# A change to a kernel

A Trainium2 kernel in Tile. Each change is traced through the code before it is run; then its result is given, and at the end why.

## The inputs

From the reference program:

~~~python
kernel_name = 'mk_conv_seq_d2_conv_nchw64_a5f704'
~~~

The reference program's inputs, by name, type and shape:

~~~text
x: float32 [8, 64, 64, 64]
L0_conv_wq: float32 [64, 64]
L0_conv_bq: float32 [64]
L0_conv_wk: float32 [64, 64]
L0_conv_bk: float32 [64]
L0_conv_wv: float32 [64, 64]
L0_conv_bv: float32 [64]
L1_conv_move1: float32 [1, 64, 1, 1]
L1_conv_w1: float32 [64, 64, 1, 1]
L1_conv_cb1: float32 [64]
L1_conv_gamma1: float32 [64]
L1_conv_beta1: float32 [64]
L1_conv_rm1: float32 [64]
L1_conv_rv1: float32 [64]
L1_conv_move3: float32 [1, 64, 1, 1]
L1_conv_w3: float32 [64, 64, 3, 3]
L1_conv_cb3: float32 [64]
L1_conv_gamma3: float32 [64]
L1_conv_beta3: float32 [64]
L1_conv_rm3: float32 [64]
L1_conv_rv3: float32 [64]
L1_conv_move5: float32 [1, 64, 1, 1]
L1_conv_w5: float32 [64, 64, 5, 5]
L1_conv_cb5: float32 [64]
L1_conv_gamma5: float32 [64]
L1_conv_beta5: float32 [64]
L1_conv_rm5: float32 [64]
L1_conv_rv5: float32 [64]
L1_conv_gw: float32 [64, 16]
L1_conv_gb: float32 [64]
~~~

## The kernel

This version passes the check below. Parts that the changes do not touch are left out, as marked.

~~~python
from contextlib import ExitStack
import concourse.bass as bass
import concourse.tile as tile
from concourse import mybir
from concourse._compat import with_exitstack
from concourse.masks import make_identity
F32 = mybir.dt.float32
BF16 = mybir.dt.bfloat16
I32 = mybir.dt.int32
AF = mybir.ActivationFunctionType
ALU = mybir.AluOpType
AX = mybir.AxisListType
PSUM = bass.MemoryType.PSUM
P = 128
C = 64
HH = 64
N = HH * HH
KS = (1, 3, 5)
QB = 512
NQ = N // QB
NK = N // P
ROWS = QB // HH
SPLIT = [slice(0, 224), slice(224, QB)]
H = C
# ... lines 25 to 28 left out
PARTS = ((slice(0, 384), 1), (slice(384, QB), 4))
LOW, HIGH = 1e-20, 1e20
@with_exitstack
def conv_seq_kernel(ctx, tc, x, wqv, wk, wv, w1, w3, w5, wtap, gw, out):
# ... lines 33 to 35 left out
    of = out.rearrange("b c h w -> (b c) (h w)")
    img = [slice(0, C), slice(C, P)]
    cp = ctx.enter_context(tc.tile_pool(name="const", bufs=1))
# ... lines 39 to 41 left out
    fp = ctx.enter_context(tc.tile_pool(name="fp", bufs=1))
    sm = ctx.enter_context(tc.tile_pool(name="small", bufs=2))
    dp = ctx.enter_context(tc.tile_pool(name="dram", bufs=2, space=bass.MemoryType.DRAM))
    ps_s = ctx.enter_context(tc.tile_pool(name="ps_s", bufs=2, space=PSUM))
    ps_a = ctx.enter_context(tc.tile_pool(name="ps_a", bufs=1, space=PSUM))
    ps_m = ctx.enter_context(tc.tile_pool(name="ps_m", bufs=2, space=PSUM))
    def m_tile(name):
        return ps_m.tile([P, QB], F32, tag="m", name=name)
    def x_tile(name):
        return xp.tile([P, N], F32, tag="x", name=f"x_{name}")
    def load_x(name, rows, queues=(nc.sync,)):
        xt = x_tile(name)
        for c in range(4):
            cols = bass.ts(c, N // 4)
# ... lines 56 to 82 left out
    ones = cp.tile([P, P], F32, tag="ones", name="ones")
    nc.vector.memset(ones, 1.0)
    ident = cp.tile([P, P], F32, tag="ident", name="ident")
    make_identity(nc, ident)
# ... lines 87 to 112 left out
    bv2 = cp.tile([P, 1], F32, tag="bv2", name="bv2")
    ngb = cp.tile([P, 1], F32, tag="ngb", name="ngb")
    inv = cp.tile([P, 3], F32, tag="inv", name="inv")
    def warm(n):
        t = m_tile("warm")
        for _ in range(n):
            nc.tensor.matmul(t[:, 0:P], ones, ones, start=True, stop=True)
    def projection():
        t = m_tile("mm_p")
        nc.tensor.matmul(t[:, 0:P], wq_s, wk_s, start=True, stop=True)
        nc.vector.tensor_copy(mm, t[:, 0:P])
    def key_bias():
        t = m_tile("kb_p")
        nc.tensor.matmul(t[:, 0:1], wk_s, bq_s, start=True, stop=True)
        nc.vector.tensor_copy(kb, t[:, 0:1])
    def vectors():
        nc.vector.tensor_scalar(inv, rv, BN_EPS, None, ALU.add)
        nc.vector.tensor_scalar(bv2, bv_s, 2.0, None, ALU.mult)
        nc.vector.tensor_scalar(ngb, gb_s, -1.0, None, ALU.mult)
        nc.scalar.activation(inv, inv, AF.Sqrt)
        nc.scalar.activation(lim[:, 2:3], ones[:, 0:1], AF.Exp)
    sf = cp.tile([P, 3], F32, tag="sf", name="sf")
    nm = cp.tile([P, 3], F32, tag="nm", name="nm")
    def weight_mean(n):
        one = slice(n, n + 1)
        nc.vector.tensor_reduce(nm[:, one], w_all[:, taps[n]], AX.X, ALU.add, negate=True)
        nc.vector.tensor_scalar(nm[:, one], nm[:, one], 1.0 / (C * KS[n] ** 2), None, ALU.mult)
    def weight_scale(n):
        one = slice(n, n + 1)
        nc.vector.tensor_reduce(
            sf[:, one], w_all[:, taps[n]], AX.X, ALU.add, apply_absolute_value=True
        )
        nc.vector.tensor_scalar(sf[:, one], sf[:, one], 1.0 / (C * KS[n] ** 2), None, ALU.mult)
# ... lines 146 to 149 left out
    def norms():
        nc.vector.reciprocal(inv, inv)
        nc.vector.tensor_tensor(inv, inv, gamma, ALU.mult)
        nc.vector.tensor_tensor(scale, inv, sf, ALU.mult)
        for i, (n, f) in enumerate(((1, 1 / 24), (2, 1 / 360), (2, 1 / 45))):
            nc.vector.tensor_scalar(frac[:, i : i + 1], scale[:, n : n + 1], f, None, ALU.mult)
        nc.vector.tensor_tensor(sh3, cb, rm, ALU.subtract)
        nc.vector.tensor_tensor(sh3, sh3, inv, ALU.mult)
        nc.vector.tensor_tensor(sh3, sh3, beta, ALU.add)
        nc.vector.tensor_reduce(shift, sh3, AX.X, ALU.add)
    diag = cp.tile([C, 3, C], F32, tag="diag", name="diag")
    nmb = cp.tile([P, 3, C], F32, tag="nmb", name="nmb")
    def mean_rows():
        for n in range(3):
            nc.vector.tensor_scalar(diag[:, n, :], ident[0:C, 0:C], nm[0:C, n : n + 1], None, ALU.mult)
    def mean_rows_out():
        pm = m_tile("nmb_p")
        nc.tensor.matmul(
            pm[:, 0 : 3 * C], ones[0:C, :], diag.rearrange("p n c -> p (n c)"), start=True, stop=True
        )
        nc.vector.tensor_copy(nmb, pm[:, 0 : 3 * C].rearrange("p (n c) -> p n c", c=C))
# ... lines 171 to 180 left out
        at = FIRST[k // 2] + k * r
        return wt[:, at : at + k, :].rearrange("p k c -> p (k c)")
    def weight_combinations(k):
# ... lines 184 to 186 left out
        def ones_():
# ... lines 188 to 193 left out
            if k == 5:
                ts(w[:, 0:2, :], w[:, 0:2, :], 5.0, None, ALU.mult)
        def twos(i, g):
            stt(e, g[k - 1], 4.0, g[k - 3], ALU.mult, ALU.add)
            if k == 5:
                stt(e, e, 4.0, g[0], ALU.mult, ALU.add)
                stt(o, g[3], 4.0, g[1], ALU.mult, ALU.add)
            for f in (2.0, -2.0):
                stt(w[:, i, :], o if k == 5 else g[1], f, e, ALU.mult, ALU.add)
                i += 1
        def ends():
            ts(e, g[0], 15.0 if k == 5 else 1.0, None, ALU.mult)
            ts(o, g[k - 1], -15.0 if k == 5 else 4.0, None, ALU.mult)
        steps = [ones_, lambda: twos(2, g)]
        if k == 5:
            steps.append(lambda: twos(4, g[::-1]))
        return steps + [ends]
    class Pair:
        def __init__(self, name, xt):
            self.name, self.x = name, xt
            self.xs = sm.tile([P, 8], F32, tag="xs", name=f"xs_{name}")
            self.q, self.x2, self.s, self.y1, self.acc, self.o = {}, {}, {}, {}, {}, {}
            self.sides = []
            self.es, self.r, self.joint, self.sc, self.gap, self.t = {}, {}, None, None, None, None
        def tile(self, pool, tag, i, shape=(P, QB), dtype=F32):
            return pool.tile(list(shape), dtype, tag=tag, name=f"{tag}_{self.name}_{i}")
        def mean_part(self, c, cols, scalar=False):
            if scalar:
                junk = sm.tile([P, N // 4], BF16, tag="cl", name=f"mean_{self.name}_{c}")
                nc.scalar.activation(
                    junk[:, 0 : cols.stop - cols.start],
                    self.x[:, cols],
                    AF.Identity,
                    accum_out=self.xs[:, c : c + 1],
                )
            else:
                nc.vector.tensor_reduce(self.xs[:, c : c + 1], self.x[:, cols], AX.X, ALU.add)
        def mean_sum(self, parts=4):
            self.xm = self.tile(sm, "xm", 0, (P, 1))
            nc.vector.tensor_reduce(self.xm, self.xs[:, 0:parts], AX.X, ALU.add)
        def mean_scores(self):
            self.pm = m_tile(f"pm_{self.name}")
            for b in range(2):
                nc.tensor.matmul(
                    self.pm[img[b], 0:1], mm[img[b], img[b]], self.xm[img[b]], start=True, stop=True
                )
# ... lines 240 to 245 stand in the diff
            self.v = self.tile(xp, "v", 0, (P, NK, P))
            wx = self.wx = self.tile(sm, "wx", 0, (P, C + 2))
            for b in range(2):
                nc.vector.tensor_copy(wx[img[b], 0:C], wv_s[img[b], img[b]])
# ... lines 250 to 255 stand in the diff
            nc.vector.tensor_copy(q[img[0]], self.pq[0][img[0]])
            nc.scalar.copy(q[img[1]], self.pq[1][img[1]])
        def early_values(self):
            pv = self.pv = acc_banks(f"pv_{self.name}_e")
            for i in range(4):
                for h in range(2):
                    for b in range(2):
                        nc.tensor.matmul(
                            pv[b][img[h], i * C : (i + 1) * C],
                            self.x[img[b], bass.ds(i * P + h * H, H)],
                            self.wx[img[b], 0:C],
                            start=True,
                            stop=True,
                        )
        def early_values_out(self):
            for b in range(2):
# ... lines 272 to 294 stand in the diff
            for b in range(2):
                nc.scalar.activation(
                    e[:, b, :], ps[:, b, :], AF.Exp, scale=1.0 / 8.0, bias=self.add[:, b, j, 1:2]
                )
            return e
        def early_unary(self):
            self.eu = self.tile(sm, "eu", 0, (P, 2, NK))
            nc.scalar.activation(self.eu[:, :, 0:4], self.add[:, :, :, 0], AF.Exp)
        def mean_to_queries(self, qb):
            q = self.q[qb]
            nc.vector.tensor_scalar(q, q, self.mx, None, ALU.subtract)
        def values(self, g, unary=True):
            pv = ps_s.tile([P, 2, QB], F32, tag="s", name=f"pv_{self.name}_{g}")
            w = C + 1
            for i in range(4):
                for h in range(2):
                    for b in range(2):
                        nc.tensor.matmul(
                            pv[img[h], b, i * w : (i + 1) * w],
                            self.x[img[b], bass.ds((4 * g + i) * P + h * H, H)],
                            self.wx[img[b], 0:w],
                            start=True,
                            stop=True,
                        )
            pvv = pv[:, :, 0 : 4 * w].rearrange("p b (t c) -> p b t c", c=w)
            nc.scalar.copy(
                self.v[:, 4 * g : 4 * g + 4, :].rearrange("p t (b c) -> p b t c", b=2),
                pvv[:, :, :, 0:C],
            )
            if unary:
                if g == 0:
                    self.eu = self.tile(sm, "eu", 0, (P, 2, NK))
                nc.scalar.activation(
                    self.eu[:, :, 4 * g : 4 * g + 4], pvv[:, :, :, C], AF.Exp
                )
        def unary_part(self, g):
            t = self.tile(sm, "cl", g)
            tv = t.rearrange("p (t b c) -> p b t c", b=2, c=C)
            nc.vector.tensor_tensor(
                tv,
                self.v[:, 4 * g : 4 * g + 4, :].rearrange("p t (b c) -> p b t c", b=2),
                self.eu[:, :, 4 * g : 4 * g + 4].unsqueeze(3).broadcast_to([P, 2, 4, C]),
                ALU.mult,
            )
            if g == 0:
                self.vu = t
            else:
                if g == 1:
                    old, self.vu = self.vu, self.tile(fp, "vu", 0)
                else:
                    old = self.vu
                nc.vector.tensor_tensor(self.vu, old, t, ALU.add)
        def unary_sum(self):
            for w in (2 * P, P):
# ... lines 349 to 369 stand in the diff
            for b in range(2):
                nc.vector.tensor_scalar(wu[img[b], img[b]], ones[img[b], 0:C], u[img[b]], None, ALU.mult)
            us = self.tile(sm, "us", 0, (P, NQ))
            ux = self.tile(sm, "ux", 0, (P, NQ))
            um = self.tile(sm, "um", 0, (P, NQ))
            def logits(nb, again):
                pu = m_tile(f"pu_{self.name}_{nb}_{again}")
                nc.tensor.matmul(pu, wu, self.x[:, bass.ts(nb, QB)], start=True, stop=True)
                return pu
            for nb in range(NQ):
                nc.vector.tensor_reduce(um[:, nb : nb + 1], logits(nb, 0), AX.X, ALU.max)
            top = self.tile(sm, "top", 0, (P, 1))
            nc.vector.tensor_reduce(top, um, AX.X, ALU.max, negate=True)
            for nb in range(NQ):
                one = slice(nb, nb + 1)
                eu = self.tile(sm, "cl", f"e{nb}")
                nc.scalar.activation(eu, logits(nb, 1), AF.Exp, bias=top, accum_out=us[:, one])
                nc.vector.scalar_tensor_tensor(
                    eu, eu, 1.0, self.x[:, bass.ts(nb, QB)], ALU.mult, ALU.mult, accum_out=ux[:, one]
                )
            su = self.tile(sm, "su", 1, (P, 1))
            xu = self.tile(sm, "xu", 0, (P, 1))
            nc.vector.tensor_reduce(su, us, AX.X, ALU.add)
            nc.vector.tensor_reduce(xu, ux, AX.X, ALU.add)
            nc.vector.reciprocal(su, su)
            nc.vector.tensor_tensor(xu, xu, su, ALU.mult)
            po = m_tile(f"pw_{self.name}")
            nc.tensor.matmul(po[:, 0:1], wv_s, xu, start=True, stop=True)
            self.ou = self.tile(sm, "ou", 0, (P, 1))
            nc.vector.tensor_tensor(self.ou, po[:, 0:1], bv2, ALU.add)
        def check(self, r, i, sides=(0, 1)):
            w = r.shape[-1]
            for side in sides:
                if w <= 8:
                    junk = self.tile(sm, "ck", f"{i}_{side}", (P, 8), BF16)
                else:
                    junk = self.tile(fp, "rc", f"ck_{i}_{side}", dtype=BF16)
                nc.scalar.activation(
                    junk[:, 0:w],
                    r,
                    AF.Sign,
                    bias=lim[:, side : side + 1],
                    scale=1.0 - 2.0 * side,
                    accum_out=fit[:, side, i : i + 1],
                )
        def query_tiles(self, qb, two=None):
            self.pq = (two or misc_banks)(f"pq_{self.name}_{qb}")
        def queries(self, qb, b):
            nc.tensor.matmul(
                self.pq[b][img[b], :],
                mm[img[b], img[b]],
                self.x[img[b], bass.ts(qb, QB)],
# ... lines 422 to 424 left out
        def queries_out(self, qb):
            q = self.q[qb] = self.tile(sm, "q", qb)
            nc.vector.tensor_scalar(q[img[0]], self.pq[0][img[0]], self.mx[img[0]], None, ALU.subtract)
            nc.scalar.activation(q[img[1]], self.pq[1][img[1]], AF.Identity, bias=self.nmx[img[1]])
# ... lines 429 to 436 left out
        def split_queries(self, qb, b, h):
            c = SPLIT[h]
            w = c.stop - c.start
            data = self.x[img[b], bass.ts(qb, QB)][:, c] if h == b else self.xc[img[h], 0:w]
            nc.tensor.matmul(
                self.pq[h][img[b], 0:w], mm[img[h], img[h]], data, start=True, stop=True
            )
        def split_queries_out(self, qb):
            q = self.q[qb] = self.tile(sm, "q", qb)
            data = [self.pq[h][:, 0 : c.stop - c.start] for h, c in enumerate(SPLIT)]
            nc.vector.tensor_scalar(q[:, SPLIT[0]], data[0], self.mx, None, ALU.subtract)
            nc.scalar.activation(q[:, SPLIT[1]], data[1], AF.Identity, bias=self.nmx)
        def scores(self, qb, j, neg=None, part=(slice(0, QB), 1), exp=True):
            cols, n = part
            w = cols.stop - cols.start
            name = f"{self.name}_{qb}_{cols.start}_{j}"
            ps = ps_s.tile([P, 2, QB], F32, tag="s", name=f"ps_{name}")
            for i in range(n):
                for h in range(2):
                    for b in range(2):
                        nc.tensor.matmul(
                            ps[img[h], b, i * w : (i + 1) * w],
                            self.x[img[b], bass.ds((n * j + i) * P + h * H, H)],
                            self.q[qb][img[b], cols],
                            start=True,
                            stop=neg is None,
                        )
            if not exp:
                return ps
            if neg is not None:
                for b in range(2):
                    nc.tensor.matmul(ps[:, b, :], ones[img[b], :], neg[img[b], :], start=False, stop=True)
            e = ep.tile([P, 2, QB], F32, tag="e", name=f"e_{name}")[:, :, 0 : n * w]
            nc.scalar.activation(e, ps[:, :, 0 : n * w], AF.Exp, scale=1.0 / 8.0)
            return e
        def weighted(self, qb, j, e, part=(slice(0, QB), 1)):
            cols, n = part
            w = cols.stop - cols.start
            if j == 0:
                self.acc[qb] = acc_banks(f"acc_{self.name}_{qb}_{cols.start}")
            for t in range(n * j, n * j + n):
                at = (t - n * j) * w
                for b in range(2):
                    for h in range(2):
                        nc.tensor.matmul(
                            self.acc[qb][h][img[b], 0:w],
                            self.v[img[h], t, img[b]],
                            e[img[h], b, at : at + w],
# ... lines 485 to 498 stand in the diff
            acc, w = self.acc.pop(qb), cols.stop - cols.start
            if cols.start == 0:
                self.o[qb] = [self.tile(fp, f"o{h}", qb) for h in range(2)]
            nc.scalar.copy(self.o[qb][0][:, cols], acc[0][:, 0:w])
            nc.vector.tensor_copy(self.o[qb][1][:, cols], acc[1][:, 0:w])
        def add_in_dram(self, qb, e, first=False):
            if first:
                self.sent = self.tile(dp, "es", qb, (4, 32, 4, QB // 2))
            out = self.sent.rearrange("g i q c -> (g i) (q c)")
            e = e.rearrange("p b c -> p (b c)")
            if first:
                nc.gpsimd.dma_start(out=out, in_=e)
            else:
                nc.gpsimd.dma_start(out=out, in_=e, accum_op=ALU.add)
        def send(self, qb):
            self.add_in_dram(qb, self.es.pop(qb))
        def gather(self, qb):
            self.parts = self.tile(ep, "e", f"parts_{qb}", (P, 4, QB // 2))
            for q in range(4):
                nc.sync.dma_start(
                    out=self.parts[32 * q : 32 * q + 32, :, :],
                    in_=self.sent[:, :, q, :].rearrange("g i c -> i g c"),
                )
        def fold_first(self, qb):
            two = [self.parts[:, 2 * i : 2 * i + 2, :] for i in range(2)]
            nc.vector.tensor_tensor(two[0], two[0], two[1], ALU.add)
            self.rc = self.tile(fp, "rc", qb, (P, QB // 2))
        def fold(self, qb):
            parts, f, t = self.parts, self.rc, self.parts[:, 0, :]
            nc.vector.tensor_tensor(f, parts[:, 0, :], parts[:, 1, :], ALU.add)
            nc.vector.transpose(out=t, in_=f)
        def fold_last(self, qb):
            t = self.parts[:, 0, :]
            nc.vector.tensor_reduce(
                rec, t.rearrange("p (k i) -> p k i", i=32), AX.X, ALU.add
            )
            nc.vector.reciprocal(rec, rec)
            nc.vector.transpose(out=self.rc, in_=rec.unsqueeze(2).broadcast_to([P, 8, 32]))
        def spread(self, qb):
            rows = self.tile(dp, "rc", qb, (4, QB // 2))
            nc.sync.dma_start(out=rows, in_=self.rc[0:P:32, :])
            self.r[qb] = self.tile(fp, "r", qb)
            for b in range(2):
                nc.sync.dma_start(
                    out=self.r[qb][img[b], :],
                    in_=rows[2 * b : 2 * b + 2, :].rearrange("s c -> (s c)").unsqueeze(0).broadcast_to([C, QB]),
                )
        def sums_wide(self, qb, part=(slice(0, QB), 1)):
            cols, n = part
            w = cols.stop - cols.start
            sums = m_tile(f"su_{self.name}_{qb}_{cols.start}")
            es = self.es.pop(qb)
            for i in range(n):
                for b in range(2):
                    nc.tensor.matmul(
                        sums[img[b], 0:w],
                        ones[:, 0:C],
                        es[:, b, i * w : (i + 1) * w],
# ... lines 557 to 560 left out
        def reciprocals_wide(self, qb, cols):
            if cols.start == 0:
                self.r[qb] = self.tile(fp, "r", qb)
            for a in range(cols.start, cols.stop, P):
                c = slice(a, min(a + P, cols.stop))
                sums, at = self.sums_p
                nc.vector.reciprocal(self.r[qb][:, c], sums[:, c.start - at : c.stop - at])
        def added(self, qb, cols=slice(0, QB)):
# ... lines 569 to 572 left out
        def finish(self, qb, cols=slice(0, QB)):
            x2 = self.x2[qb][:, cols]
            nc.vector.tensor_tensor(x2, x2, self.r[qb][:, cols], ALU.mult)
            nc.vector.scalar_tensor_tensor(
                x2, x2, self.ou, self.x[:, bass.ts(qb, QB)][:, cols], ALU.add, ALU.add
# ... lines 578 to 580 left out
        def join_blocks(self):
            y = [self.tile(sm, "cl", f"j{p}", (P, 2 * QB), BF16) for p in (P, C)]
            self.joint = y, self.tile(sm, "es", "j", (P, 2 * QB))
            for i in range(2):
                cols = bass.ts(i, QB)
                self.y1[NQ - 2 + i] = [t[:, cols] for t in y]
                self.s[NQ - 2 + i] = self.joint[1][:, cols]
        def signs(self, qb, r0=0, r1=ROWS, copy=nc.sync.dma_start):
            if qb not in self.y1:
                self.y1[qb] = [
                    sm.tile([p, QB], BF16, tag=f"y{p}", bufs=4, name=f"y{p}_{self.name}_{qb}")
# ... lines 592 to 596 left out
        def signs_wide(self, qb, n, r0=0, r1=ROWS, copies=(nc.sync.dma_start,) * 2):
# ... lines 598 to 620 left out
        def combine(self, k, y, d, f, t):
# ... lines 622 to 631 left out
            def plus_minus(i, a, by, b):
                for r in range(2):
# ... lines 634 to 636 left out
                    else:
                        stt(out, a, by, b, ALU.mult, op)
            if k == 5:
                d, d4 = d
                def differences():
                    tt(d, y[:, 0:10, :], y[:, 2:12, :], ALU.subtract)
                    nc.vector.tensor_scalar(d4, d, 4.0, None, ALU.mult)
# ... lines 644 to 647 left out
                def second():
                    stt(f[:, 2], pairs(y, 3), -9.0, f[:, 2], ALU.mult, ALU.add)
                    tt(f[:, 3], pairs(d4, 0), pairs(d4, 4), ALU.add)
                def third():
                    stt(ends(f), pairs(d, 2), -17.0, f[:, 3], ALU.mult, ALU.add)
                    plus_minus(0, one(2, 1), None, one(2, 0))
                def fourth():
                    for r in range(2):
                        stt(
                            t[:, 4 + 2 * r : 6 + 2 * r, :], one(0, 0), 2.0 - 4.0 * r, one(0, 1), ALU.mult, ALU.add
# ... lines 658 to 660 left out
            def differences():
                tt(d[:, 0:8, :], y[:, 0:8, :], y[:, 2:10, :], ALU.subtract)
                stt(f[:, 0], pairs(y, 1), -4.0, pairs(y, 3), ALU.mult, ALU.add)
                plus_minus(0, one(0, 1), None, one(0, 0))
            def last():
                a = pairs(d, 1)
                for r in range(2):
                    stt(
                        t[:, 4 + 2 * r : 6 + 2 * r, :], a[:, :, 0:w], 4.0 * r - 2.0, a[:, :, w:], ALU.mult, ALU.subtract
                    )
                stt(ends(f), pairs(d, 0), 4.0, pairs(d, 2), ALU.mult, ALU.subtract)
# ... lines 672 to 720 left out
        def gap_column(self):
            if self.gap is None:
                self.gap, self.n_gaps = self.tile(sm, "gap", 0, (P, 2 * NQ)), 0
# ... lines 724 to 728 left out
        def hold(self, z, i, n, by, vector=False):
# ... lines 730 to 734 left out
            if vector:
                nc.vector.tensor_scalar(out, z, frac[:, by : by + 1], None, ALU.mult)
            else:
                nc.scalar.activation(out, z, AF.Identity, scale=frac[:, by : by + 1])
        def join(self, z, i, n):
            out = self.t[:, i : i + n, :].rearrange("p n w -> p (n w)")
            nc.vector.scalar_tensor_tensor(out, z, frac[:, 1:2], out, ALU.mult, ALU.add)
# ... lines 742 to 751 left out
        def end_products(self, qb):
            sv = self.s[qb].rearrange("p (q r) -> p q r", q=2)
            for n, at in ((6, 0), (7, 3 * HH)):
                out = sv[:, :, at : at + HH]
                nc.vector.scalar_tensor_tensor(
                    out, self.t[:, n, :].rearrange("p (q w) -> p q w", w=HH), 6.0, out, ALU.mult, ALU.add
                )
            self.t = None
        def add_pair(self, qb, n):
            sv = self.s[qb].rearrange("p (q i r) -> p q i r", q=2, i=2)
            x = self.pairs[:, n].rearrange("p q i w -> p q (i w)")
            for i, by in enumerate(((-4.0, -4.0), (1.0, 4.0), (1.0, 0.25))[n]):
                gap = dict(accum_out=self.gap_column()) if n == 2 else {}
                out = sv[:, :, i, :]
                nc.vector.scalar_tensor_tensor(out, x, by, out, ALU.mult, ALU.add, **gap)
        def rows(self, qb):
            return qb * ROWS, ROWS, self.y1[qb]
        def joint_rows(self, r0, r1):
            y = [t[:, r0 * HH : r1 * HH] for t in self.joint[0]]
            return N // HH - 2 * ROWS + r0, r1 - r0, y
        def conv_tap(self, rows, z, b, h, n, i, first, last):
# ... lines 773 to 775 left out
            else:
                r, c = TAPS[n][i]
                src = sy[n][0] if h == b else (self.sc3, self.sc)[n - 1]
                data = src[img[h], bass.ds(r0 + r, nr), c : c + HH]
# ... lines 780 to 786 left out
        def convs_out(self, rows, z, n, late=False):
# ... lines 788 to 800 left out
            for h in range(len(z[n])):
                gap = dict(accum_out=self.gap_column()) if n == 2 and (late or h == 1) else {}
                if late and (n, h) == (2, 0):
                    side = self.tile(fp, ("vu", "xc")[len(self.sides)], "late", (P, w))
# ... lines 805 to 808 left out
                else:
                    nc.vector.scalar_tensor_tensor(
                        s, z[n][h][:, 0:w], scale[:, n : n + 1], s, ALU.mult, ALU.add, **gap
# ... lines 812 to 815 left out
        def gate_mean(self):
            self.ga = self.tile(sm, "ga", 0, (P, 1))
            self.n_mean = self.n_gaps
            nc.vector.tensor_reduce(self.ga, self.gap[:, 0 : self.n_gaps], AX.X, ALU.add)
        def gate_logits(self):
            self.pg = m_tile(f"pg_{self.name}")
# ... lines 822 to 834 left out
        def gate_out(self):
            self.gt = self.tile(sm, "gt", 0, (P, 1))
            nc.scalar.activation(self.gt, self.pg[:, 0:1], AF.Exp, bias=ngb, scale=-1.0 / N)
            nc.vector.tensor_scalar(self.gt, self.gt, 1.0, None, ALU.add)
            nc.vector.reciprocal(self.gt, self.gt)
        def store(self, qb, rows, parts=1):
            s, x2, w = self.s.pop(qb), self.x2.pop(qb), QB // parts
            for i in range(parts):
                c = bass.ts(i, w)
                nc.vector.scalar_tensor_tensor(s[:, c], s[:, c], self.gt, x2[:, c], ALU.mult, ALU.add)
# ... lines 845 to 871 left out
        for at in range(max(len(seq) for seq in seqs.values())):
# ... lines 873 to 893 left out
    def mix_rows(q, c):
# ... lines 895 to 917 left out
        for _, h, b, (n, i, _) in order:
            if n == ("q",):
                q[0].split_queries(q[1], b, h)
            elif n == (1,):
                if left[n] == 2:
                    p.z1 = m_tile(f"z{p.name}_{qb}_1")
                p.conv_tap((r0, ROWS, y), [[p.z1]], b, 0, 0, 0, True, True)
            else:
                if banks5 is None:
                    banks5 = score_banks(f"z{p.name}_{qb}_5")
                if n[0] == 3:
                    if acc is None:
                        acc = acc_banks(f"z{p.name}_{qb}_3")
                    z = acc[n[1] // 4][:, bass.ts(n[1] % 4, 2 * HH)]
                elif n[1] in (4, 5):
                    z = banks5[0][:, bass.ts(n[1] - 4, 2 * HH)]
                elif n[1] < 4:
                    z = banks5[1][:, bass.ts(n[1], 2 * HH)]
                else:
                    if ends is None:
                        ends = m_tile(f"z{p.name}_{qb}_5e")
                    z = ends[:, bass.ts(n[1] - 6, 2 * HH)]
# ... lines 940 to 949 left out
            elif n == (3, 3):
                p.hold(acc[0], 0, 4, 0)
        if c is not None:
            p.join(ends[:, 0 : 4 * HH], 6, 2)
            p.join(banks5[1], 0, 4)
    def one_bank(name):
        return [m_tile(name)]
    def banks(pool, tag):
        def two(name):
            t = pool.tile([P, 2, QB], F32, tag=tag, name=name)
            return [t[:, 0, :], t[:, 1, :]]
        return two
    quarters = [slice(c * N // 4, (c + 1) * N // 4) for c in range(4)]
    score_banks = banks(ps_s, "s")
    def score_tiles(name):
        return [ps_s.tile([P, 2, QB], F32, tag="s", name=f"{name}_{h}")[:, 0, :] for h in range(2)]
    def acc_banks(name):
        return [ps_a.tile([P, QB], F32, tag=f"acc{h}", name=f"{name}_{h}") for h in range(2)]
    def misc_banks(name):
        return [m_tile(f"{name}_{h}") for h in range(2)]
    def rows_of(pr):
        return slice(pr * P, (pr + 1) * P)
    def attend(pairs, early):
        pending = None
        n_blocks = n_pairs * NQ
        def block(g):
            return pairs[g // NQ], g % NQ
        def rows(g):
            return pairs[g // NQ], pairs[g // NQ].rows(g % NQ)
        def plan(g):
            at = {}
            def put(i, f, *a):
                at.setdefault(i, []).append((f, a))
            pr, qb = divmod(g, NQ)
            def nx():
                return pairs[pr + 1]
            if g >= 1:
                p, b = block(g - 1)
                put(0, p.weighted_out, b)
                put(0, p.send, b)
                put(0, p.gather, b)
            def both():
                q = block(g + 1) if g + 1 < n_blocks else None
                mix_rows(q, rows(g - 3) if g >= 3 else None)
            if g >= 1:
                put(0, both)
# ... lines 996 to 1001 stand in the diff
                put(1 if pr else 3, pairs[g // NQ].unary_out)
            if g == 1:
                put(5, mean_rows_out)
            if g >= 3:
                p3, b3 = block(g - 3)
                put(1, p3.begin_rows, b3)
                put(2, p3.sums_of_pairs)
                put(3, p3.odd_powers)
                put(3, p3.end_products, b3)
                put(4, p3.add_pair, b3, 0)
                put(8, p3.add_pair, b3, 1)
                put(9, p3.add_pair, b3, 2)
            if g >= 1:
                put(5, p.fold_first, b)
                put(6, p.fold, b)
                put(7, p.fold_last, b)
                put(8, p.spread, b)
                put(9, p.check_block, b, 0)
                put(11, p.check_block, b, 1)
                at0 = 13 if g < n_blocks - 1 else 11
                put(at0, p.added, b)
                put(at0 + 2, p.finish, b)
                put(at0 + (3 if g < n_blocks - 1 else 4), p.signs_wide, b, 2)
                put(at0 + (5 if g < n_blocks - 1 else 6), p.signs_wide, b, 1)
                put(at0 + 7, p.signs, b)
            if g + 2 < n_blocks:
                put(2, lambda: block(g + 2)[0].copy_x(block(g + 2)[1], (g + 2) // NQ * P))
            if 2 <= g < n_blocks - 1:
                p2, b2 = block(g - 2)
                for i in range(5):
                    put(18 + i, p2.row_step, b2, 5, i)
                put(22, p2.row_copies, 5)
                for i in range(2):
                    put(23 + i, p2.row_step, b2, 3, i)
                put(24, p2.row_copies, 3)
            if g == n_blocks - 4:
                put(14, p.copy_tile)
            if qb == 2 and pr >= 1:
                put(11, pairs[pr - 1].gate_mean)
                put(13, pairs[pr - 1].gate)
            if qb in (2, 3) and pr >= 1:
                for i in range(NQ // 2):
                    put((15, 12)[qb - 2] + 4 * i, pairs[pr - 1].store, NQ // 2 * (qb - 2) + i, rows_of(pr - 1))
            if g == 0:
                for i in range(NQ):
                    if i > 0:
# ... lines 1048 to 1062 left out
            if pr + 1 < n_pairs:
                if qb == 2:
                    def begin():
                        pairs[pr + 1] = Pair(str(pr + 1), x_tile(str(pr + 1)))
                    def load(cols):
                        nc.sync.dma_start(out=nx().x[:, cols], in_=xf[rows_of(pr + 1), cols])
                    put(1, begin)
                    for c in range(8):
                        put(9 + 2 * c, load, bass.ts(c, N // 8))
                if qb == 3:
                    for c in range(8):
                        cols = slice(c * QB, (c + 1) * QB)
                        put(14 + 2 * c, lambda c=c, cols=cols: nx().mean_part(c, cols, True))
                    put(30, lambda: nx().mean_sum(8))
                if qb >= 4:
                    for h in range(2):
                        i = 2 * (qb - 4) + h
                        put(14 + 8 * h, lambda i=i: nx().values(i))
                        put(17 + 8 * h, lambda i=i: nx().unary_part(i))
                    if qb == NQ - 1:
                        put(28, lambda: nx().unary_sum())
            if g == n_blocks - 1:
                put(1, pairs[-1].join_blocks)
            return at
        def plan_last():
            at, (first, _) = {}, PARTS
            for i, steps in plan(n_blocks - 1).items():
                at[i * QB // first[0].stop] = steps
            def put(i, f, *a):
                at.setdefault(i, []).append((f, a))
            p, b = pairs[-1], NQ - 1
            cols = first[0]
            r1 = cols.stop // HH
            put(NK - 5, lambda: mix(None, rows(n_blocks - 3), one_bank, score_banks))
            put(NK - 2, lambda: mix(None, (p, p.joint_rows(0, 6)), one_bank, score_banks))
            put(NK, p.weighted_out, b, cols)
            put(NK + 1, p.added, b, cols)
            put(NK + 1, p.sums_wide, b, first)
            put(NK + 1, p.reciprocals_wide, b, cols)
            put(NK + 2, p.finish, b, cols)
            put(NK + 3, lambda: p.check(p.r[b][:, cols], n_blocks - 1))
            put(NK + 4, p.signs_wide, b, 2, 0, r1)
            put(NK + 5, p.signs_wide, b, 1, 0, r1)
            put(NK + 6, p.signs, b, 0, r1)
            return at
        for g in range(n_blocks):
            pr, qb = divmod(g, NQ)
            last = g == n_blocks - 1
            at = plan_last() if last else plan(g)
            p = pairs[pr]
            parts = PARTS if last else ((slice(0, QB), 1),)
            steps = [(part, j) for part in parts for j in range(NK // part[1])]
            for i, (part, j) in enumerate(steps):
                first = g == 0 and j < len(early)
                e = early[j] if first else p.scores(qb, j, None, part)
# ... lines 1118 to 1124 stand in the diff
            assert not at, at.keys()
        pending[0].weighted(*pending[1], pending[2])
        pending[0].summed(*pending[1])
        p, b = pairs[-1], NQ - 1
        part = PARTS[1]
        cols = part[0]
        r0, r1 = cols.start // HH, ROWS
        p.weighted_out(b, cols)
        p.sums_wide(b, part)
        p.added(b, cols)
        p.reciprocals_wide(b, cols)
        p.check(p.r[b][:, cols], n_pairs * (NQ + 1), (0,))
        p.finish(b, cols)
        for n in (2, 1):
            p.signs_wide(b, n, r0, r1, None)
            p.copy_signs(b, n, r0, r1, (nc.vector.tensor_copy, nc.gpsimd.tensor_copy))
        p.signs(b, r0, r1, nc.gpsimd.tensor_copy)
        def acc_bank(h):
            return lambda name: [ps_a.tile([P, QB], F32, tag=f"acc{h}", name=name)]
        def count(side):
            p.check(p.r[b][:, cols], n_pairs * (NQ + 1), (side,))
        mix(None, (p, p.joint_rows(6, 12)), acc_bank(0), score_banks, True)
        p.gate_mean()
        mix(None, (p, p.joint_rows(12, 16)), acc_bank(1), score_banks, True, [(count, 1)])
        p.gate_logits()
# ... lines 1150 to 1155 stand in the diff
        p.gate_out()
        p.sides_in()
# ... lines 1158 to 1165 stand in the diff
            nc.scalar.dma_start(out=of[rows_p, bass.ts(i, QB)], in_=p.s[i])
        p.store(2, rows_p, parts=2)
        good = sm.tile([P, 1], I32, tag="good", name="good")
        nc.vector.tensor_copy(good, pb[:, 0:1])
        for i in range(3, NQ):
            p.store(i, rows_p)
        return good
    with tc.manual_schedule():
        first = Pair("0", xt)
        warm(6)
        projection()
        vectors()
        key_bias()
        warm(6)
        first.mean_part(0, quarters[0])
        first.query_tiles(0, score_tiles)
        for b in range(2):
            first.queries(0, b)
        first.early_queries(0)
        early = [first.scores(0, j, exp=False) for j in range(2)]
        first.mean_part(1, quarters[1], True)
        first.mean_part(2, quarters[2])
        for c in range(2):
            first.mean_part(3 + c, slice(N * (6 + c) // 8, N * (7 + c) // 8), c == 1)
        first.value_tiles()
        first.early_values()
        load_weights()
        first.mean_sum(5)
        first.mean_scores()
        first.mean_scores_out()
# ... lines 1196 to 1205 stand in the diff
    with tc.If(n_good < P):
        neg = fp.tile([P, QB], F32, tag="t5", name="neg")
        nc.vector.memset(neg, 0.0)
        with tc.For_i(0, n_pairs * P, P) as row:
            rows = bass.ds(row, P)
            p = Pair("g", load_x("g", rows))
            for c in range(4):
                p.mean_part(c, quarters[c])
# ... lines 1214 to 1219 stand in the diff
                p.values(g, unary=False)
            for qb in range(NQ):
                mix((p, qb), None)
                for h in range(QB // P):
                    part = sm.tile([P, 2, NQ], F32, tag="part", name=f"part_{qb}_{h}")
                    for kb_ in range(NQ):
                        ps = ps_s.tile([P, 2, QB], F32, tag="s", name=f"px_{qb}_{h}_{kb_}")
                        for b in range(2):
                            nc.tensor.matmul(
                                ps[:, b, :],
                                p.q[qb][img[b], bass.ts(h, P)],
                                p.x[img[b], bass.ts(kb_, QB)],
                                start=True,
                                stop=True,
                            )
                        nc.vector.tensor_reduce(part[:, :, kb_], ps, AX.X, ALU.max)
                    nm = sm.tile([P, 2], F32, tag="nmx", name=f"nmx_{qb}_{h}")
                    nc.vector.tensor_reduce(nm, part, AX.X, ALU.max, negate=True)
                    pn = m_tile(f"pn_{qb}_{h}")
                    for b in range(2):
                        nc.tensor.matmul(
                            pn[C * b : C * b + 1, 0:P], nm[:, b : b + 1], ident, start=True, stop=True
                        )
                        nc.vector.tensor_copy(
                            neg[C * b : C * b + 1, bass.ts(h, P)], pn[C * b : C * b + 1, 0:P]
                        )
                for j in range(NK):
                    e = p.scores(qb, j, neg)
                    p.weighted(qb, j, e)
                    p.summed(qb, j, e)
                p.weighted_out(qb)
                p.sums_wide(qb)
                p.reciprocals_wide(qb, slice(0, QB))
                p.added(qb)
                p.finish(qb)
            p.copy_tile()
            for qb in range(NQ):
                for n in (1, 2):
                    p.signs_wide(qb, n)
            for qb in range(NQ):
                p.signs(qb)
                mix(None, (p, p.rows(qb)), acc_banks, score_banks)
            p.gate_mean()
            p.gate()
            for qb in range(NQ):
                p.store(qb, rows)
# ... lines 1266 to 1314 left out
~~~

## The check

Each version is built for the chip and then run in the instruction-level simulator with its race detector on. The run must end, and the outputs must be finite and agree with the reference within bounds. A version can fail by a data race, a semaphore race, a deadlock, NaN or inf, wrong values, a read of memory that it has not written, or a refusal by the build. The simulator fills memory that was never written with NaN and refuses most reads of bytes that still belong to an earlier tile. Tile gives a tile its slot at its first write; tiles of one tag take their slots in the order in which the code first writes them, while other ready work may be reordered; a deadlock over slots is found when the kernel is built. The race detector takes semaphore waits and drains, with what follows from them, as order. Queue order serves between TensorE's matmuls and transposes, except in the row-tile case below; on another engine it does not order a compute instruction's write after an earlier compute instruction's read, whatever the distance. It also counts as data races, when nothing orders them, two engines on one PSUM bank and 32-partition quadrant, reads included; two matmuls from different row tiles of one tiling mode into one bank and quadrant; and two Pool instructions in which different Q7 cores both read or both write the same 16 partitions, the cores being counted from each operand's start partition. A wait on an engine's compute instruction covers its earlier compute instructions. Most reads of SBUF or PSUM bytes last written under another tensor's name are refused, padding included.

## Change 1, to the kernel above

~~~diff
--- before.py
+++ after.py
@@ -240,6 +240,7 @@
         def mean_scores_out(self):
             self.mx = self.tile(sm, "mx", 0, (P, 1))
             nc.vector.tensor_scalar(self.mx, self.pm[:, 0:1], 1.0 / N, None, ALU.mult)
+        def minus_mean_scores(self):
             self.nmx = self.tile(sm, "nmx", 0, (P, 1))
             nc.vector.tensor_scalar(self.nmx, self.pm[:, 0:1], -1.0 / N, None, ALU.mult)
         def value_tiles(self):
@@ -250,6 +251,10 @@
         def value_weights(self, tiles=True):
             if tiles:
                 self.value_tiles()
+            else:
+                nc.vector.tensor_scalar(
+                    self.wx[:, C + 1 : C + 2], self.pm[:, 0:1], -1.0 / (8 * N), None, ALU.mult
+                )
             nc.vector.tensor_tensor(self.wx[:, C : C + 1], self.mx, kb, ALU.add)
         def early_queries(self, qb):
             q = self.q[qb] = self.tile(sm, "q", qb)
@@ -272,23 +277,23 @@
                 nc.scalar.copy(
                     self.v[:, 0:4, img[b]], self.pv[b][:, 0 : 4 * C].rearrange("p (t c) -> p t c", c=C)
                 )
-        def early_columns(self):
-            nc.vector.tensor_scalar(self.wx[:, C + 1 : C + 2], self.nmx, 1.0 / 8.0, None, ALU.mult)
-            pb = misc_banks(f"pb_{self.name}_e")
-            for i in range(4):
+        def early_columns(self, i0):
+            if i0 == 0:
+                self.add = self.tile(sm, "add", 0, (P, 2, 4, 2))
+            pb = misc_banks(f"pb_{self.name}_e{i0}")
+            for i in range(2):
                 for h in range(2):
                     for b in range(2):
                         nc.tensor.matmul(
                             pb[b][img[h], 2 * i : 2 * i + 2],
-                            self.x[img[b], bass.ds(i * P + h * H, H)],
+                            self.x[img[b], bass.ds((i0 + i) * P + h * H, H)],
                             self.wx[img[b], C : C + 2],
                             start=True,
                             stop=True,
                         )
-            self.add = self.tile(sm, "add", 0, (P, 2, 4, 2))
             for b in range(2):
                 nc.vector.tensor_copy(
-                    self.add[:, b], pb[b][:, 0:8].rearrange("p (t c) -> p t c", c=2)
+                    self.add[:, b, i0 : i0 + 2], pb[b][:, 0:4].rearrange("p (t c) -> p t c", c=2)
                 )
         def early_exponentials(self, ps, j):
             e = ep.tile([P, 2, QB], F32, tag="e", name=f"e_{self.name}_e{j}")
@@ -349,21 +354,21 @@
                 nc.vector.tensor_tensor(
                     self.vu[:, 0:w], self.vu[:, 0:w], self.vu[:, w : 2 * w], ALU.add
                 )
-            su = self.tile(sm, "su2", 0, (P, 2))
-            nc.vector.tensor_reduce(su, self.eu, AX.X, ALU.add)
-            self.eub = self.tile(sm, "cl", "s")[:, 0:P]
+            nc.vector.tensor_reduce(self.vu[:, P : P + 2], self.eu, AX.X, ALU.add)
+        def unary_end(self):
+            self.po = m_tile(f"po_{self.name}")
+            nc.tensor.matmul(self.po[:, 0 : P + 2], ones, self.vu[:, 0 : P + 2], start=True, stop=True)
+        def unary_out(self):
+            po = self.po
+            su, raw = (self.tile(sm, n, 0, (P, 1)) for n in ("su", "raw"))
             for b in range(2):
-                nc.vector.tensor_scalar(self.eub[:, img[b]], ones[:, 0:C], su[:, b : b + 1], None, ALU.mult)
-        def unary_end(self):
-            po = self.po = m_tile(f"po_{self.name}")
-            nc.tensor.matmul(po[:, 0:1], self.vu[:, 0:P], ones[:, 0:1], start=True, stop=True)
-            nc.tensor.matmul(po[:, 1:2], self.eub, ones[:, 0:1], start=True, stop=True)
-        def unary_out(self):
-            su = self.tile(sm, "su", 0, (P, 1))
-            nc.vector.reciprocal(su, self.po[:, 1:2])
+                nc.vector.reciprocal(su[img[b]], po[img[b], P + b : P + b + 1])
             self.check(su, n_pairs * NQ + int(self.name))
+            nc.vector.scalar_tensor_tensor(
+                self.tile(sm, "cl", "o")[:, 0:P], po[:, 0:P], 1.0, ident, ALU.mult, ALU.mult, accum_out=raw
+            )
             self.ou = self.tile(sm, "ou", 0, (P, 1))
-            nc.vector.scalar_tensor_tensor(self.ou, self.po[:, 0:1], su, bv2, ALU.mult, ALU.add)
+            nc.vector.scalar_tensor_tensor(self.ou, raw, su, bv2, ALU.mult, ALU.add)
         def shifted_unary(self):
             u = self.tile(sm, "u", 0, (P, 1))
             nc.vector.tensor_tensor(u, self.mx, kb, ALU.add)
@@ -485,14 +490,14 @@
                             start=(t == 0),
                             stop=(t == NK - 1),
                         )
-        def summed(self, qb, j, e, dram=False):
+        def summed(self, qb, j, e, dram=False, begin=nc.vector):
             if dram and j in DRAM_TILES:
                 self.add_in_dram(qb, e, j == DRAM_TILES[0])
             elif j == 0:
                 self.first = e
             elif j == 1:
                 self.es[qb] = self.tile(sm, "es", qb, (P, 2, QB))[:, :, 0 : e.shape[-1]]
-                nc.vector.tensor_tensor(self.es[qb], self.first, e, ALU.add)
+                begin.tensor_tensor(self.es[qb], self.first, e, ALU.add)
             else:
                 nc.vector.tensor_tensor(self.es[qb], self.es[qb], e, ALU.add)
         def weighted_out(self, qb, cols=slice(0, QB)):
@@ -996,6 +1001,7 @@
             if qb == 4 and pr + 1 < n_pairs:
                 put(1, lambda: nx().mean_scores())
                 put(1, lambda: nx().mean_scores_out())
+                put(1, lambda: nx().minus_mean_scores())
                 put(2, lambda: nx().value_weights())
             if qb == 0 and pr >= 1 or g == 1:
                 put(1 if pr else 3, pairs[g // NQ].unary_end)
@@ -1118,7 +1124,8 @@
                 new = (p, (qb, j, e), part)
                 if pending is not None:
                     pending[0].weighted(*pending[1], pending[2])
-                    pending[0].summed(*pending[1], g < n_blocks - 1)
+                    begin = nc.gpsimd if pending[2] == PARTS[1] else nc.vector
+                    pending[0].summed(*pending[1], g < n_blocks - 1, begin)
                 for f, a in at.pop(i, ()):
                     f(*a)
                 pending = new
@@ -1150,6 +1157,8 @@
         nb_ = sm.tile([P, 1], F32, tag="nb", name="nb")
         nc.vector.tensor_reduce(nb_, fit, AX.XY, ALU.add)
         nc.vector.tensor_scalar(nb_, nb_, n_pairs * (16.0 * NQ + 2.0) - 16.0 + 2 * QB, None, ALU.is_equal)
+        pb = m_tile("pb")
+        nc.tensor.matmul(pb[:, 0:1], ones, nb_, start=True, stop=True)
         pre = acc_banks("pre")
         for i in range(2):
             nc.tensor.matmul(pre[i], ident, p.x2[i], start=True, stop=False)
@@ -1158,8 +1167,6 @@
         diag_g = sm.tile([P, P], F32, tag="diag_g", bufs=1, name="diag_g")
         nc.scalar.activation(diag_g, ident, AF.Identity, scale=p.gt)
         rows_p = rows_of(n_pairs - 1)
-        pb = m_tile("pb")
-        nc.tensor.matmul(pb[:, 0:1], ones, nb_, start=True, stop=True)
         for i in range(2):
             nc.tensor.matmul(pre[i], diag_g, p.s[i], start=False, stop=True)
             nc.scalar.copy(p.s[i], pre[i])
@@ -1196,10 +1203,12 @@
         warm(3)
         first.early_values_out()
         first.value_weights(False)
-        first.early_columns()
+        first.early_columns(0)
         early = [first.early_exponentials(ps, j) for j, ps in enumerate(early)]
+        first.minus_mean_scores()
+        first.mean_to_queries(0)
+        first.early_columns(2)
         first.early_unary()
-        first.mean_to_queries(0)
         mix((first, 1), None)
         good = attend([first] + [None] * (n_pairs - 1), early)
     n_good = nc.values_load(good[0:1, 0:1])
@@ -1214,6 +1223,7 @@
             p.mean_sum()
             p.mean_scores()
             p.mean_scores_out()
+            p.minus_mean_scores()
             p.value_weights()
             p.shifted_unary()
             for g in range(NQ):
~~~

### Trace

1. Hunks in the diff's order.
   - `mean_scores_out`: split. `nmx` (pool `small`) moves to `minus_mean_scores`, which still reads `self.pm` (PSUM, pool `ps_m`, tag `m`).
   - `value_weights(False)`: writes `wx[:, 65:66]` from `pm`.
   - `early_columns(i0)`: runs twice, each run taking two `m` tiles and filling half of `add`.
   - `unary_sum`/`unary_end`/`unary_out`: the sums of `eu` go to `vu[:, 128:130]`. One matmul makes 130 columns of `po`, and a diagonal is taken through `ident`. New tag `raw`; tag `su2` and the `eub` tile are gone.
   - `summed`: takes a `begin` engine, with Pool for the first add of `PARTS[1]`.
   - `plan`: calls `minus_mean_scores` between `mean_scores_out` and `value_weights`.
   - Tail: the `pb` matmul moves ahead of `pre`.
   - Start-up: new order around the two `early_columns` calls, with `minus_mean_scores` after the first of them and after the exponentials.
   - Fallback loop: calls `minus_mean_scores` directly.

2. Values of `wx[:, 65]`. Before, it was `nmx / 8` with `nmx = -pm/N`; now it is `pm * (-1/(8N))`, the same number. `value_tiles` allocates `wx` as `(P, C + 2)`, so column 65 is in range. In start-up both columns 64 and 65 are written before `early_columns(0)` reads `C : C + 2`. VectorE may read one PSUM input. This part closes.

3. Columns of `add`, shape (128, 2, 4, 2). Is any entry read unwritten? Call 0 writes `0:2` and call 2 writes `2:4`, each from `pb[b][:, 0:4]`. The matmuls fill `2*i : 2*i+2` for i = 0 and 1, on both halves h, so columns 0 to 3 of all 128 partitions are filled. Data offsets are `(0+i)*P` and `(2+i)*P`. The exponentials read `add[:, b, j, 1:2]` for j = 0 and 1, after call 0. `early_unary` reads all four, after call 2. No unwritten byte is read.

4. Row tiles inside `pb`. `b` picks partitions 0–63 or 64–127 of the operands, hence the row tile, and also the PSUM tile `pb[b]`. Each row tile therefore has its own bank. `h` picks the output half and the data columns, not the row tile, so no bank holds writes from two row tiles.

5. `unary_out`. `ones.T @ vu[:, 0:130]` puts the sum of column c on every partition. Multiplying by `ident` and accumulating leaves sum p on partition p, which is what `vu.T @ ones` gave. `po[img[b], 128+b]` is image b's sum of `eu`. Does the write to `vu[:, 128:130]` destroy a live addend? The last trip of `for w in (2 * P, P)` reads `vu[:, 128:256]` before it, and Tile tracks that dependency. `vu` has 512 columns, and 130 fp32 columns are 520 bytes, within one 2 KiB bank. `po` is the only PSUM input of each vector instruction. The junk tile is fully written and never read. The numbers hold.

6. Pool add. For `PARTS[1]` the pending pair at j = 1 has `first` and `e` as SBUF tiles, and `es` is an SBUF tile. GpSimd may do a two-input add there; the Trainium skill says it is slower and cannot touch PSUM, and no PSUM operand appears. Later VectorE adds to `es` depend on it through Tile's semaphores. The positional arguments `(qb, j, e), dram, begin` match the signature.

7. Tail. `pg` occupies one `m` slot until `gate_out`; `pb` takes the other and is read by `good` later. Two slots cover these two tiles. `nb_` is written just before the matmul. `pre` uses the acc tags. This closes on the printed lines.

8. Pair loop and fallback. There `minus_mean_scores` directly follows `mean_scores_out`, before any other `m` tile, so `pm` is released as early as before.

9. Start-up slots of tag `m`. `ps_m` has `bufs=2`. The first writes of tag `m` from `mean_scores` to `early_columns(2)`, in code order, are:
   - `pm_0` in `mean_scores`;
   - `warm` in `warm(3)`;
   - `pb_0_e0_0` and `pb_0_e0_1` in `early_columns(0)`;
   - the two tiles of `early_columns(2)`.

   `pm_0` takes slot A and `warm` takes slot B. The warm tile has no reader, so B frees once its matmuls end, and `pb_0_e0_0` can take B. Where does `pb_0_e0_1` go?

10. Slot A frees only after the last access to `pm_0`. Before the change the last one was the `nmx` line in `mean_scores_out`, ahead of `early_columns`. Now it is `nc.vector.tensor_scalar(self.nmx, self.pm[:, 0:1], ...)`, called after `early_columns(0)` and the exponentials. Could B serve twice? No: `pb_0_e0_0` is read by `tensor_copy(self.add[:, 0, 0:2], ...)`, and its i = 0, h = 1 matmul stands behind the first matmul into `pb_0_e0_1` in TensorE order. The two tiles must live together.

11. The cycle, with the code's order kept on each engine. TensorE's first write of `pb_0_e0_1` needs slot A, which needs VectorE's `nmx` instruction. In VectorE order that stands after both copies to `add`. The copy of `pb[0]` needs all four matmuls into it, three of which follow the blocked one on TensorE. The loop is closed, and no semaphore value can free it.

12. Could reordering break it? The `nmx` instruction depends only on `pm` and a free `nmx` slot, so a free scheduler could hoist it above the copies. This block, however, stands in `with tc.manual_schedule():`, and the code places its steps by hand (`put(i, ...)`, `warm(3)` between steps), which points to the written order being kept. How far the builder may hoist here is not printed; this is the remaining uncertainty.

13. Weighing. Values, operands and unwritten bytes close. The one open place is `pm_0` held across `early_columns(0)`, which needs three live `m` tiles in two slots. In written order this is a certain cycle, found when the kernel is built and ahead of any simulated value. The forecast is a deadlock over the slots of tag `m`. If the builder hoists the `nmx` line, the version should pass, with that delayed `pm` read as its riskiest access.

Verdict before the run: it deadlocks (chance of passing: 24 in 100).

### Result

The version deadlocked.

~~~text
DeadlockException: Deadlock detected!
Tile pb_0_e0_1_239 (needed by I-241, InstMatmult from kernel.py::287) is waiting for a slot of tag 'm' of pool 'ps_m' (bufs=2); all of that tag's slots are held by pb_0_e0_0_238, pm_0_224.
If the tiles on a line above must be live at the same time, raise bufs= for their tag or give some of them another tag.
  line 1321, in kernel: with tile.TileContext(nc) as tc:
~~~

## Trying a fix

Steps 10 and 11 found it: `pb_0_e0_1` waits for tag `m`, whose two slots `pm_0` and `pb_0_e0_0` hold. The delayed `nmx` can stop reading `pm`; taking it from `mx` keeps its late place, where hoisting the call would not.

~~~diff
--- before.py
+++ after.py
@@ -243,5 +243,5 @@
         def minus_mean_scores(self):
             self.nmx = self.tile(sm, "nmx", 0, (P, 1))
-            nc.vector.tensor_scalar(self.nmx, self.pm[:, 0:1], -1.0 / N, None, ALU.mult)
+            nc.vector.tensor_scalar(self.nmx, self.mx, -1.0, None, ALU.mult)
         def value_tiles(self):
             self.v = self.tile(xp, "v", 0, (P, NK, P))
~~~

The last reader of `pm_0` becomes the `wx` column in `value_weights(False)`, ahead of `early_columns(0)`, so its slot frees for `pb_0_e0_1`. N is 4096, a power of two, so negating `mx` gives the same `nmx`. No tile is added. The remaining risk is a fault that the build stopped short of, such as the tail's earlier `pb` or the Pool add; both look sound on the printed lines. Chance of passing: 86 in 100.

The patched version passed the check.

The run confirms that the slots of tag `m` now suffice; the patched version was not run on a chip. The patch cures the fault for the check, and gives up no part of the change: `minus_mean_scores` keeps its late place, with `nmx` now read from `mx` in the pair loop and the fallback too. More `bufs` is no alternative: `ps_s`, `ps_a` and `ps_m` already fill the eight banks. No hunk was tested alone.

## Why change 1 failed

A slot of tag `m` is held until the last access to its tile, and `ps_m` has two; the rule comes from the code and the message. Before the change, `nmx` was written inside `mean_scores_out`, so every read of `pm` preceded the `pb` tiles. The message prints the slot holders but not the order on each engine; that `tc.manual_schedule()` keeps the written order is likely, and both runs agree.

On a chip. The build stops while the instructions are being ordered, so no program exists and nothing reaches a chip.

The trace in hindsight. Steps 9 to 11 decided it. Step 12 left open whether the builder would hoist the `nmx` line; the result settles that it did not escape the cycle. Step 7 says that it closes "on the printed lines", yet the rest of `gate_logits` and the body of `sides_in` are left out; the patched version keeps that early `pb` matmul and passed, so the two-slot count there held. Step 5 is wrong in a detail, that the junk tile is fully written: that tile of tag `cl` has 512 columns and only `[:, 0:P]` of it is written, which does no harm because nothing reads it. The trace named no second fault, and the run of the patched version showed none.

To carry over. When a change delays the last access to a pool tile, count the tiles of its tag that must be live together up to that access against `bufs`, and check whether the access, in the order that is kept, itself waits behind a tile that needs the slot.
